# A change to a kernel

A Trainium2 kernel in raw Bass. Each change is traced through the code before it is run; then its result is given, and at the end why.

## The inputs

From the reference program:

~~~python
kernel_name = 'mk_prb_d1_jaxref_r8_3e673c'
~~~

The reference program's inputs, by name, type and shape:

~~~text
L0_attn_x: float32 [8, 512, 128]
L0_attn_ln_g: float32 [128]
L0_attn_ln_b: float32 [128]
L0_attn_combine_w: float32 [128, 256]
L0_attn_combine_b: float32 [128]
L0_attn_f_in_w: float32 [512, 128]
L0_attn_f_conv_w: float32 [256, 4]
L0_attn_f_conv_b: float32 [256]
L0_attn_f_x_w: float32 [40, 256]
L0_attn_f_dt_w: float32 [256, 8]
L0_attn_f_dt_b: float32 [256]
L0_attn_f_A_log: float32 [256, 16]
L0_attn_f_D: float32 [256]
L0_attn_f_out_w: float32 [128, 256]
L0_attn_b_in_w: float32 [512, 128]
L0_attn_b_conv_w: float32 [256, 4]
L0_attn_b_conv_b: float32 [256]
L0_attn_b_x_w: float32 [40, 256]
L0_attn_b_dt_w: float32 [256, 8]
L0_attn_b_dt_b: float32 [256]
L0_attn_b_A_log: float32 [256, 16]
L0_attn_b_D: float32 [256]
L0_attn_b_out_w: float32 [128, 256]
L0_ffn_router_w: float32 [8, 128]
L0_ffn_gate_w: float32 [8, 352, 128]
L0_ffn_up_w: float32 [8, 352, 128]
L0_ffn_down_w: float32 [8, 128, 352]
~~~

## The kernel

This version passes the check below. Parts that the changes do not touch are left out, as marked.

~~~python
from contextlib import ExitStack
import concourse.bass as bass
from concourse import mybir
F32 = mybir.dt.float32
I32 = mybir.dt.int32
U32 = mybir.dt.uint32
ALU = mybir.AluOpType
ACT = mybir.ActivationFunctionType
AX_X = mybir.AxisListType.X
P = 128
NB, L, H = 8, 512, 128
KB = L // P
NBLK = NB * KB
DI, DS, DR, NTAP = 256, 16, 8, 4
NDBC = DR + 2 * DS
G, DD = 4, 32
R = DS // G
J = DI // DD
RH = 2
NSTEP = J * R // RH
UNITS = 2 * NB
E, IF, IFP = 8, 352, 384
NCH = IFP // P
NTILE = NBLK + E - 1
# ... lines 25 to 30 stand in the diff
class Queue:
    def __init__(self, own):
        self.ops, self.own, self.met = [], own, {}
    def wait(self, *marks):
        for mark in marks:
            if mark is None:
                continue
            flow, value = mark
            if self.met.get(id(flow), 0) >= value:
                continue
            self.met[id(flow)] = value
            self.ops.append(lambda e, s=flow.sem, v=value: e.wait_ge(s, v))
    def run(self, fn, signal=True, flow=None, by=1):
        if not signal:
            self.ops.append(fn)
            return None
        flow = flow or self.own
        flow.value += by
        self.ops.append(lambda e: fn(e).then_inc(flow.sem, by))
        return flow, flow.value
# ... lines 51 to 58 stand in the diff
            return ctx.enter_context(nc.sbuf_tensor(name, shape, dt))
        def flow(name):
            return Flow(ctx.enter_context(nc.semaphore(name)))
        def dram(name, shape, dt=F32):
            return nc.dram_tensor(name, shape, dt, kind="Internal").ap()
        xn_d = dram("xn_scratch", (NBLK * P, H))
        xn2_d = dram("xn2_scratch", (NBLK * P, H))
        base_d = dram("base_scratch", (NBLK * P, H))
        attn_d = dram("attn_scratch", (NBLK * P, H))
        sorted_d = dram("sorted_tokens", (NTILE * P, H))
        ffn_d = dram("sorted_ffn", (NTILE * P, H))
        delta_d = dram("delta_scratch", (2, DD, J, L))
        du_d = dram("du_scratch", (2, DD, J, L))
        dbc_d = dram("dbc_scratch", (2, NDBC, L))
        def by_batch(t, b):
            return t.rearrange("(b k p) h -> b p k h", b=NB, p=P)[b]
        cst = sb("cst", [P, C_END])
        ones = sb("ones", [P, P])
        neg_half = sb("neg_half", [P, KB])
        w_in = sb("w_in", [P, 2, NTAP + 1, DI])
        w_x = sb("w_x", [P, 2, 2, NDBC])
        w_dt = sb("w_dt", [DR, 2, DI])
        diag_D = sb("diag_D", [P, 2, 2, P])
        w_out = sb("w_out", [P, 2, 2, H])
# ... lines 83 to 89 stand in the diff
        stats = sb("stats", [P, KB, 6])
        moments = sb("moments", [P, KB, 2])
        rstd = sb("rstd", [P, KB])
        rstd2 = sb("rstd2", [P, KB])
        xnT = sb("xnT", [P, L])
        xn2_in = sb("xn2_in", [P, KB, H])
        xpad = sb("xpad", [P, 2, L + 6])
        xi = sb("xi", [P, 2, 2, L])
        tmpA = sb("tmpA", [P, 2, L])
        tmpB = sb("tmpB", [P, 2, L])
# ... lines 100 to 111 stand in the diff
        base_in = sb("base_in", [P, KB, H])
        NW = 3
        gu_w = sb("gu_w", [P, NW, 2, IFP])
        dn_w = sb("dn_w", [P, NW, NCH, H])
        xs = sb("xs", [P, 2, H])
        xsT = sb("xsT", [P, 2, P])
        th_f = sb("th_f", [P, 2, IFP])
        act_f = sb("act_f", [P, 2, IFP])
        ys = sb("ys", [P, 2, H])
        fin = (xt, xn)
        attn_in = sb("attn_in", [P, 2, KB, H])
# ... lines 123 to 129 left out
        FB = [bank("front0"), bank("front1")]
        MB = bank("mixed")
        GB, UB, TB = bank("gate"), bank("up"), bank("turn")
        pe, act, dve, pool, sp = (Queue(flow("done_" + n)) for n in ("pe", "act", "dve", "pool", "sp"))
        fl = {}
        def dma(dst, src, name, k=0, q=None):
            key = f"dma_{name}{k}"
            if key not in fl:
                fl[key] = flow(key)
            return (q or sp).run(lambda e: e.dma_start(dst, src), flow=fl[key], by=16)
        t = {}
# ... lines 141 to 203 stand in the diff
                s = dve.run(lambda e, k=k: e.bn_stats(stats[:, k, :], src[:, k, :]))
            dve.wait(s)
            for k in range(KB):
                m = dve.run(lambda e, k=k: e.bn_aggr(moments[:, k, :], stats[:, k, :]))
            pool.wait(m, t["pow"])
            v = pool.run(lambda e: e.tensor_scalar(r[:, :], moments[:, :, 1], EPS, None, ALU.add))
            pool.wait(v)
            return pool.run(lambda e: e.tensor_tensor(r[:, :], r[:, :], neg_half[:, :], ALU.pow))
        def normalize(dst, src, r):
            for k in range(KB):
                m = dve.run(lambda e, k=k: e.tensor_scalar(
                    dst[:, k, :], src[:, k, :], moments[:, k, 0:1], r[:, k:k + 1], ALU.subtract, ALU.mult))
            return m
        def ln_load(c):
            sp.wait(t.get("xt free"))
            t["xt"] = dma(xt[:, :, :], by_batch(x, c), "xt")
        def ln_first(c):
            t["rstd"] = moments_of(xt, t["xt"], rstd)
        def ln_second(c):
# ... lines 223 to 233 stand in the diff
            t["xt free"] = dma(by_batch(base_d, c), xt[:, :, :], "baseout")
            t["base stored", c] = t["xt free"]
            pe.wait(t["xn"], t["cst"], t.get("TB free"))
            for k in range(KB):
                m = pe.run(lambda e, k=k: e.transpose(TB[:, k * P:(k + 1) * P], xn[:, k, :], ident))
            t["xn read"] = m
# ... lines 240 to 252 stand in the diff
            t["logits mm"] = m
            act.wait(m)
            t["TB free"] = act.run(lambda e: e.copy(
                logits[:, c * KB:(c + 1) * KB, :].rearrange("p k e -> p (k e)"), TB[:, 0:KB * E]))
            t["logits"] = t["TB free"]
        def batch_load(b):
# ... lines 259 to 276 stand in the diff
                    start=(k == 0), stop=(k == NTAP - 1)), signal=k == NTAP - 1)
            t["in", v, h] = m
        def z_proj(v, h):
            b, d = divmod(v, 2)
            pe.wait(t["FB free", 1 - h])
            t["z", v, h] = pe.run(lambda e: e.matmul(
                FB[1 - h][:, :], w_in[:, d, NTAP, h * P:(h + 1) * P], xpad[:, b % 2, 3:3 + L],
# ... lines 284 to 310 stand in the diff
            t["dbc mm"] = m
        def dbc_out(v):
            act.wait(t["dbc mm"], t.get("dbc stored"), t.get(("dt", v - 1, 1)))
            t["dbc"] = act.run(lambda e: e.copy(dbc[:, :], MB[0:NDBC, :]))
            t["MB free"] = t["dbc"]
            sp.wait(t["dbc"], t.get(("BC", v - 2)))
            t["dbc stored"] = dma(dbc_d[v % 2], dbc[:, :], "dbcout")
        def dt_proj(v):
            d = v % 2
            pe.wait(t["dbc"])
            for h in range(2):
# ... lines 322 to 342 stand in the diff
            for dst, row in ((B_rep, DR), (C_rep, DR + DS)):
# ... lines 344 to 369 stand in the diff
                                   .unsqueeze(0).broadcast_to([G, DD, 2 * L]), "pair", q % NP)
        def place(s):
            return s // 4, (s // 2) % 2, s % 2
        def decay(u, s):
            p, rh, jj = place(s)
            m, q, d = NSTEP * u + s, 4 * u + p, u % 2
            act.wait(t["pair", q], t["A"], t["dA0"], t.get(("scan", m - NA)))
            src = delta_rep[:, q % NP, jj, 1:L] if d == 0 else delta_rep[:, q % NP, jj, 0:L - 1]
            for r in range(RH):
                i = act.run(lambda e, r=r: e.activation(
                    dA[:, m % NA, r * L + 1:(r + 1) * L], src, ACT.Exp,
                    scale=A_sb[:, d, 2 * p + jj, RH * rh + r:RH * rh + r + 1]), signal=r == RH - 1)
            t["decay", m] = i
        def du_B(u, s):
            p, rh, jj = place(s)
            m, q = NSTEP * u + s, 4 * u + p
            dve.wait(t["pair", q], t["BC", u], t.get(("y mm", m - NH)), t["staging"])
            t["mult", m] = dve.run(lambda e: e.tensor_tensor(
                hs[:, m % NH, :].rearrange("p (r t) -> p r t", r=RH),
                du_rep[:, q % NP, jj, :].unsqueeze(1).broadcast_to([P, RH, L]),
                B_rep[:, u % 2, RH * rh:RH * rh + RH, :], ALU.mult))
            t["mult", u, s] = t["mult", m]
            t["du read", q] = t["mult", m]
        def scan(u, s):
            m, d, n = NSTEP * u + s, u % 2, RH * L
            dve.wait(t["mult", m], t["decay", m])
            a = dA[:, m % NA, 0:n] if d == 0 else dA[:, m % NA, 1:n + 1][:, ::-1]
            b = hs[:, m % NH, :] if d == 0 else hs[:, m % NH, :][:, ::-1]
            t["scan", m] = dve.run(lambda e: e.tensor_tensor_scan(b, a, b, 0.0, ALU.mult, ALU.add))
            t["pair used", 4 * u + s // 4] = t["scan", m]
        def times_C(u, s):
            p, rh, jj = place(s)
            m = NSTEP * u + s
            pool.wait(t["scan", m], t["BC", u])
            t["C mult", m] = pool.run(lambda e: e.tensor_tensor(
                hs[:, m % NH, :], hs[:, m % NH, :],
                C_rep[:, u % 2, RH * rh:RH * rh + RH, :].rearrange("p r t -> p (r t)"), ALU.mult))
            t["C mult", u, s] = t["C mult", m]
        def skip_mm(u, h):
            i = 2 * u + h
            pe.wait(t["xi", u, h], t["diag"], t.get(("gated", i - 2)))
            t["D mm", u] = pe.run(lambda e: e.matmul(Y[i % 2][:, :], diag_D[:, u % 2, h, :], xi[:, u % 2, h, :],
                                                     start=True, stop=False, skip_group_check=True))
        def sum_states(u, s):
            p, rh, jj = place(s)
            m, h = NSTEP * u + s, (2 * p) // 4
            pe.wait(t["C mult", m - 1], t["C mult", m])
            for r in range(RH):
                for w in range(2):
                    c = (2 * p + w) % 4
                    i = pe.run(lambda e, r=r, w=w, c=c: e.matmul(
                        Y[h][c * DD:(c + 1) * DD, :], sel, hs[:, (m - 1 + w) % NH, r * L:(r + 1) * L],
                        start=False, stop=(rh == 1 and r == RH - 1), skip_group_check=True),
                        signal=(r == RH - 1 and w == 1))
            t["y mm", m] = t["y mm", m - 1] = i
        def gate(u, h):
            m = NSTEP * u + 8 * h + 7
            dve.wait(t["y mm", m], t["zs", u, h], t.get(("out mm", u // 2 - 1)))
            t["gated", 2 * u + h] = dve.run(lambda e: e.tensor_tensor(
                yg[:, u % 2, h, :], Y[h][:, :], zs[:, u % 2, h, :], ALU.mult))
# ... lines 430 to 442 stand in the diff
            m = dve.run(lambda e: e.tensor_tensor(base_in[:, :, :].rearrange("p k h -> p (k h)"), MB[:, :],
                                                  base_in[:, :, :].rearrange("p k h -> p (k h)"), ALU.add))
            t["MB free"] = m
            sp.wait(m)
            t["attn stored"] = t["attn stored", b] = dma(by_batch(attn_d, b), base_in[:, :, :], "attnout")
        def scratch(i, n=NBLK * E):
            return gu_w[:, i // 3, :, :].rearrange("p a b -> p (a b)")[:, (i % 3) * 256:(i % 3) * 256 + n]
        def clear_sorted():
            sp.wait(t["sorted0"])
            flat = sorted_d.rearrange("(n p) h -> p n h", p=P)
            for n in range(0, NTILE, KB):
                w = min(KB, NTILE - n)
                t["sorted clear"] = dma(flat[:, n:n + w, :],
                                         act_f[:, :, :].rearrange("p a c -> p (a c)")[:, 0:w * H].rearrange(
                                             "p (n h) -> p n h", h=H), "clear")
        def route():
            one, val, pref, cnt, cum, tmp = (scratch(i) for i in range(6))
            ke = "p (k e) -> p k e"
            iota = cst[:, C_IOTA:C_IOTA + E].unsqueeze(1).broadcast_to([P, NBLK, E])
            best, low = small[:, 0:32], small[:, 32:64]
            def step(fn, *marks):
                dve.wait(*marks)
                m = dve.run(fn)
                dve.wait(m)
                return m
            step(lambda e: e.tensor_reduce(best, logits[:, :, :], AX_X, ALU.max), t["logits"], t["cst"])
            step(lambda e: e.tensor_tensor(val.rearrange(ke, e=E), logits[:, :, :],
                                           best.unsqueeze(2).broadcast_to([P, NBLK, E]), ALU.is_ge))
            step(lambda e: e.scalar_tensor_tensor(val.rearrange(ke, e=E), val.rearrange(ke, e=E), -float(E), iota,
                                                  ALU.mult, ALU.add))
            step(lambda e: e.tensor_reduce(low, val.rearrange(ke, e=E), AX_X, ALU.min))
            m = step(lambda e: e.tensor_tensor(one.rearrange("p (e k) -> p k e", e=E), val.rearrange(ke, e=E),
                                               low.unsqueeze(2).broadcast_to([P, NBLK, E]), ALU.is_equal))
            pe.wait(m, t["ones"], t["TB free"])
            pe.run(lambda e: e.matmul(TB[:, 0:256], tri, one, start=True, stop=True), signal=False)
            m = pe.run(lambda e: e.matmul(TB[:, 256:512], ones[:, :], one, start=True, stop=True))
            step(lambda e: e.tensor_copy(cnt, TB[:, 256:512]), m)
            t["TB free"] = step(lambda e: e.tensor_copy(pref, TB[:, 0:256]))
            step(lambda e: e.tensor_tensor_scan(cum, cst[:, C_NOTFIRST:C_NOTFIRST + 256], cnt, 0.0,
                                                ALU.mult, ALU.add))
            step(lambda e: e.tensor_tensor(pref, pref, cum, ALU.add))
            step(lambda e: e.tensor_tensor(pref, pref, cnt, ALU.subtract))
            total = cum.rearrange("p (e k) -> p e k", e=E)[:, :, NBLK - 1:NBLK].broadcast_to([P, E, NBLK])
            thr = cst[:, C_THR:C_THR + NBLK].unsqueeze(1).broadcast_to([P, E, NBLK])
            step(lambda e: e.tensor_tensor(tmp.rearrange("p (e k) -> p e k", e=E), total, thr, ALU.is_gt))
            ntile, end, first = small[:, 0:E], small[:, E:2 * E], small[:, 2 * E:3 * E]
            step(lambda e: e.tensor_reduce(ntile, tmp.rearrange("p (e k) -> p e k", e=E), AX_X, ALU.add))
            step(lambda e: e.tensor_tensor_scan(end, ones[:, 0:E], ntile, 0.0, ALU.mult, ALU.add), t["ones"])
            step(lambda e: e.tensor_tensor(first, end, ntile, ALU.subtract))
            step(lambda e: e.scalar_tensor_tensor(
                pref.rearrange("p (e k) -> p e k", e=E), first.unsqueeze(2).broadcast_to([P, E, NBLK]), float(P),
                pref.rearrange("p (e k) -> p e k", e=E), ALU.mult, ALU.add))
            step(lambda e: e.tensor_tensor(pref, pref, one, ALU.mult))
            step(lambda e: e.tensor_reduce(low, pref.rearrange("p (e k) -> p k e", e=E), AX_X, ALU.add))
            t["pos"] = step(lambda e: e.tensor_copy(pos_u[:, :], low))
            te = scratch(6, NTILE * E)
            step(lambda e: e.tensor_tensor(
                te.rearrange("p (n e) -> p n e", e=E), end.unsqueeze(1).broadcast_to([P, NTILE, E]),
# ... lines 501 to 504 left out
        def scatter(c):
            sp.wait(t["xn stored"], t.get(("scattered", c - 2)))
            src = attn_in[:, c % 2, :, :]
# ... lines 508 to 516 left out
        def expert_load(n):
            w = n % NW
            sp.wait(t["scattered", NB - 2], t["scattered", NB - 1], t["tile expert"], t.get(("down mm", n - NW)),
# ... lines 520 to 530 left out
        def expert_turn(n):
            pe.wait(t["xs", n], t["TB free"])
            t["turn xs", n] = pe.run(lambda e: e.transpose(TB[:, 0:P], xs[:, n % 2, :], ident))
        def expert_xT(n):
            act.wait(t["turn xs", n], t.get(("up mm", n - 2)))
            t["xsT", n] = act.run(lambda e: e.copy(xsT[:, n % 2, :], TB[:, 0:P]))
            t["TB free"] = t["xsT", n]
        def expert_up(n):
            w = n % NW
            pe.wait(t["xsT", n], t["weights", n], t.get(("acted", n - 1)))
            for a, dst in ((0, GB), (1, UB)):
                for c in range(NCH):
                    m = pe.run(lambda e, a=a, c=c, dst=dst: e.matmul(
                        dst[:, c * P:(c + 1) * P], gu_w[:, w, a, c * P:(c + 1) * P], xsT[:, n % 2, :],
                        start=True, stop=True), signal=c == NCH - 1)
                if a == 0:
                    t["gate mm", n] = m
            t["up mm", n] = m
        def expert_tanh(n):
            act.wait(t["gate mm", n], t.get(("acted", n - 2)))
            t["th_f", n] = act.run(lambda e: e.activation(th_f[:, n % 2, :], GB[:, 0:IFP], ACT.Tanh, scale=0.5))
        def expert_act(n):
            dve.wait(t["th_f", n], t.get(("down mm", n - 2)), t["sorted clear"])
            m = dve.run(lambda e: e.scalar_tensor_tensor(th_f[:, n % 2, :], th_f[:, n % 2, :], 1.0, GB[:, 0:IFP],
                                                         ALU.add, ALU.mult))
            dve.wait(m, t["up mm", n])
            t["acted", n] = dve.run(lambda e: e.scalar_tensor_tensor(
                act_f[:, n % 2, :], th_f[:, n % 2, :], 0.5, UB[:, 0:IFP], ALU.mult, ALU.mult))
        def expert_down(n):
            w = n % NW
            pe.wait(t["acted", n], t["TB free"])
            for c in range(NCH):
                m = pe.run(lambda e, c=c: e.matmul(TB[:, 0:H], act_f[:, n % 2, c * P:(c + 1) * P], dn_w[:, w, c, :],
                                                   start=(c == 0), stop=(c == NCH - 1)), signal=c == NCH - 1)
            t["down mm", n] = m
        def expert_out(n):
            act.wait(t["down mm", n], t.get(("ys stored", n - 2)))
            t["TB free"] = act.run(lambda e: e.copy(ys[:, n % 2, :], TB[:, 0:H]))
            sp.wait(t["TB free"])
            t["ys stored", n] = dma(ffn_d[n * P:(n + 1) * P, :], ys[:, n % 2, :], "ysout", n % 2)
        def gather(b):
            k2 = b % 2
            pool.wait(t["ys stored", NTILE - 2], t["ys stored", NTILE - 1], t.get(("out stored", b - 2)),
                      t["xt free"], t["xn stored"], t["xn read"])
            if ("gather", k2) not in fl:
                fl["gather", k2] = flow(f"dma_gather{k2}")
            for k in range(KB):
                t["gathered", b] = pool.run(lambda e, k=k: e.indirect_dma_start(
                    out=fin[k2][:, k, :], out_offset=None, in_=ffn_d,
                    in_offset=bass.IndirectOffsetOnAxis(ap=pos_u[:, b * KB + k:b * KB + k + 1], axis=0)),
                    flow=fl["gather", k2], by=16)
        def final_load(b):
            k2 = b % 2
            sp.wait(t["attn stored", b], t.get(("out stored", b - 2)), t["scattered", NB - 2 + k2])
            t["attn in", b] = dma(attn_in[:, k2, :, :], by_batch(attn_d, b), "attnin", k2)
        def final(b):
            k2 = b % 2
            dve.wait(t["attn in", b], t["gathered", b])
            m = dve.run(lambda e: e.tensor_tensor(fin[k2][:, :, :], fin[k2][:, :, :], attn_in[:, k2, :, :], ALU.add))
            sp.wait(m)
            t["out stored", b] = dma(by_batch(out, b), fin[k2][:, :, :], "out", k2)
        later = {}
# ... lines 593 to 616 stand in the diff
            at(s0 + 4, pair_load, u, 3)
# ... lines 618 to 672 stand in the diff
        block = ctx.enter_context(nc.Block())
        @block.sync
        def _(e):
            sp.play(e)
        @block.tensor
        def _(e):
            pe.play(e)
        @block.scalar
        def _(e):
# ... lines 682 to 688 left out
def shape_constants():
    import numpy as np
    c = np.zeros((P, C_END), np.float32)
    c[:, C_ID:C_ID + P] = np.eye(P)
    c[:, C_TRI:C_TRI + P] = np.triu(np.ones((P, P)), 1)
    c[:, C_SEL:C_SEL + DD] = np.tile(np.eye(DD), (G, 1))
    c[:, C_IOTA:C_IOTA + E] = np.arange(E)
    c[:, C_THR:C_THR + NBLK] = P * np.arange(NBLK)
    c[:, C_NOTFIRST:C_NOTFIRST + E * NBLK] = np.tile(np.arange(NBLK) > 0, E)
    c[:, C_TILE:C_TILE + NTILE] = np.arange(NTILE)
    return c
def kernel(**inputs):
    import numpy as np
    import concourse.bacc as bacc
    from concourse.bass_utils import run_bass_kernel_spmd
    a = {k: np.asarray(v) for k, v in inputs.items()}
    def both(name, lay):
        return np.ascontiguousarray(np.stack([lay(a[f"L0_attn_{d}_{name}"]) for d in "fb"]))
    def halves(v):
        return v.reshape(2, P).T
    gate_up = np.zeros((E, P, 2, IFP), np.float32)
    gate_up[:, :, 0, :IF] = a["L0_ffn_gate_w"].transpose(0, 2, 1)
    gate_up[:, :, 1, :IF] = a["L0_ffn_up_w"].transpose(0, 2, 1)
    down = np.zeros((E, IFP, H), np.float32)
# ... lines 713 to 731 stand in the diff
        "consts": shape_constants(),
    }
    nc = bacc.Bacc("TRN2", target_bir_lowering=False, num_devices=1)
    fed, args = {}, []
    for name, v in arrays.items():
        v = np.ascontiguousarray(v)
        fed["in_" + name] = v
        args.append(nc.dram_tensor("in_" + name, v.shape, mybir.dt.from_np(v.dtype), kind="ExternalInput").ap())
    out = nc.dram_tensor("out_0", (NBLK * P, H), F32, kind="ExternalOutput").ap()
    mamba_moe_kernel(nc, *args, out)
    r = run_bass_kernel_spmd(nc, [fed], core_ids=[0])
    return r.results[0]["out_0"].reshape(NB, L, H)
~~~

## The check

Each version is built for the chip and then run in the instruction-level simulator with its race detector on. The run must end, and the outputs must be finite and agree with the reference within bounds. A version can fail by a data race, a semaphore race, a deadlock, NaN or inf, wrong values, a read of memory that it has not written, or a refusal by the build. The simulator fills memory that was never written with NaN and refuses most reads of bytes that still belong to an earlier tile.

## Change 1, to the kernel above

~~~diff
--- before.py
+++ after.py
@@ -25,6 +25,7 @@
 EPS = 1e-5
 C_ID, C_TRI, C_SEL, C_IOTA, C_THR, C_NOTFIRST, C_TILE = 0, 128, 256, 288, 296, 328, 584
 C_END = C_TILE + NTILE
+NCOL = 14
 class Flow:
     def __init__(self, sem):
         self.sem, self.value = sem, 0
@@ -51,8 +52,8 @@
     def play(self, e):
         for op in self.ops:
             op(e)
-def mamba_moe_kernel(nc, x, in_wT, conv_wT, conv_b, x_wT, dt_wT, dt_b, A_log, Dp, out_w, comb_wT, comb_b,
-                     ln_g, ln_b, router_wT, gate_up, down, consts, out):
+def mamba_moe_kernel(nc, x, in_wT, conv_wT, x_wT, dt_wT, A_log, out_w, comb_wT, comb_b,
+                     col_vectors, router_wT, gate_up, down, consts, out):
     ctx = ExitStack()
     with ctx:
         def sb(name, shape, dt=F32):
@@ -83,7 +84,7 @@
         cols = sb("cols", [P, 16])
         A_sb = sb("A_sb", [P, 2, J, R])
         rw = sb("rw", [P, E])
-        comb_bias = sb("comb_bias", [P, H])
+        comb_bias = sb("comb_bias", [1, H])
         xt = sb("xt", [P, KB, H])
         xn = sb("xn", [P, KB, H])
         xn2 = sb("xn2", [P, KB, H])
@@ -100,12 +101,14 @@
         du = tmpB
         zs = sb("zs", [P, 2, 2, L])
         dbc = sb("dbc", [NDBC, L])
-        NP = 4
+        NP = 3
         delta_rep = sb("delta_rep", [P, NP, 2, L])
         du_rep = sb("du_rep", [P, NP, 2, L])
         B_rep = sb("B_rep", [P, 2, R, L])
         C_rep = sb("C_rep", [P, 2, R, L])
-        NA, NH, LEAD = 4, 6, 3
+        NA, NH, LEAD = 4, 8, 3
+        SUM_LAG = 1
+        LN_STEPS = 7
         dA = sb("dA", [P, NA, RH * L + 1])
         hs = sb("hs", [P, NH, RH * L])
         yg = sb("yg", [P, 2, 2, L])
@@ -141,63 +144,64 @@
         ident = cst[:, C_ID:C_ID + P]
         tri = cst[:, C_TRI:C_TRI + P]
         sel = cst[:, C_SEL:C_SEL + DD]
-        t["cst"] = dma(cst[:, :], consts, "w")
         cwb = delta_rep[:, :, :, :].rearrange("p a b c -> p (a b c)")[:, 0:2 * NTAP * DI].rearrange(
             "p (d k c) -> p d k c", d=2, k=NTAP)
         inw_t = du_rep[:, :, :, :].rearrange("p a b c -> p (a b c)")[:, 0:2 * 2 * DI].rearrange(
             "p (d c) -> p d c", d=2)
         outw_t = hs[:, 0, 0:2 * DI].rearrange("p (d c) -> p d c", d=2)
         combw_t = hs[:, 1, 0:2 * H].rearrange("p (d o) -> p d o", d=2)
-        for d in range(2):
-            dma(cwb[:, d, :, :], conv_wT[d].rearrange("k c -> (k c)").unsqueeze(0).broadcast_to([P, NTAP * DI]), "w")
-            dma(inw_t[:, d, :], in_wT[d], "w")
-            dma(w_x[:, d, :, :], x_wT[d], "w")
-            dma(w_dt[:, d, :], dt_wT[d], "w")
-            dma(cols[:, 2 * d:2 * d + 2], conv_b[d], "w")
-            dma(cols[:, 4 + 2 * d:6 + 2 * d], dt_b[d], "w")
-            dma(cols[:, 8 + 2 * d:10 + 2 * d], Dp[d], "w")
-            dma(A_sb[:, d, :, :], A_log[d], "w")
-            dma(outw_t[:, d, :], out_w[d], "w")
-            dma(combw_t[:, d, :], comb_wT[:, d, :], "w")
-        dma(cols[:, 12:13], ln_g, "w")
-        dma(cols[:, 13:14], ln_b, "w")
-        dma(rw[:, :], router_wT, "w")
-        weights_in = dma(comb_bias[:, :], comb_b.broadcast_to([P, H]), "w")
+        t["xt"] = dma(xt[:, :, :], by_batch(x, 0), "xt")
+        dma(cwb.rearrange("p d k c -> p (d k c)"), conv_wT.unsqueeze(0).broadcast_to([P, 2 * NTAP * DI]), "wfront")
+        dma(inw_t, in_wT, "wfront")
+        dma(cols[:, 0:NCOL], col_vectors, "wfront")
+        t["cst"] = front_weights_in = dma(cst[:, :], consts, "wfront")
+        dma(w_x[:, :, :, :], x_wT, "w", q=act)
+        dma(w_dt[:, :, :], dt_wT, "w", q=act)
+        dma(A_sb[:, :, :, :], A_log, "w", q=act)
+        dma(outw_t, out_w, "w", q=act)
+        dma(combw_t, comb_wT, "w", q=act)
+        dma(rw[:, :], router_wT, "w", q=act)
+        weights_in = dma(comb_bias[:, :], comb_b, "w", q=act)
         def conv_bias(d, h):
             return cols[:, 2 * d + h:2 * d + h + 1]
         def dt_bias(d, h):
             return cols[:, 4 + 2 * d + h:5 + 2 * d + h]
         t["ones"] = dve.run(lambda e: e.memset(ones[:, :], 1.0))
         t["pow"] = dve.run(lambda e: e.memset(neg_half[:, :], -0.5))
-        t["xpad0"] = dve.run(lambda e: e.memset(xpad[:, :, :], 0.0))
-        t["dA0"] = dve.run(lambda e: e.memset(dA[:, :, :], 0.0))
-        t["sorted0"] = dve.run(lambda e: e.memset(act_f[:, :, :], 0.0))
-        dve.wait(weights_in)
-        for d in range(2):
-            t["w_in"] = dve.run(lambda e, d=d: e.scalar_tensor_tensor(
-                w_in[:, d, 0:NTAP, :], inw_t[:, d, 0:DI].unsqueeze(1).broadcast_to([P, NTAP, DI]), 0.5,
-                cwb[:, d, :, :], ALU.mult, ALU.mult))
-            t["w_in"] = dve.run(lambda e, d=d: e.tensor_scalar(
-                w_in[:, d, NTAP, :], inw_t[:, d, DI:2 * DI], 0.5, None, ALU.mult))
-            for h in range(2):
-                t["diag"] = dve.run(lambda e, d=d, h=h: e.tensor_scalar(
-                    diag_D[:, d, h, :], ident, cols[:, 8 + 2 * d + h:9 + 2 * d + h], None, ALU.mult))
-        t["conv_bias"] = dve.run(lambda e: e.tensor_scalar(cols[:, 0:4], cols[:, 0:4], 0.5, None, ALU.mult))
-        act.wait(weights_in)
-        a1 = act.run(lambda e: e.activation(A_sb[:, :, :, :], A_sb[:, :, :, :], ACT.Exp))
-        dve.wait(a1)
-        t["A"] = dve.run(lambda e: e.tensor_scalar(A_sb[:, :, :, :], A_sb[:, :, :, :], -1.0, None, ALU.mult))
-        pe.wait(weights_in)
-        for d in range(2):
-            for h in range(2):
-                m = pe.run(lambda e, d=d, h=h: e.matmul(
-                    MB[:, (2 * d + h) * H:(2 * d + h + 1) * H], outw_t[:, d, h * P:(h + 1) * P],
-                    combw_t[:, d, :], start=True, stop=True))
-        dve.wait(m)
-        t["w_out"] = dve.run(lambda e: e.tensor_copy(
-            w_out[:, :, :, :].rearrange("p d h o -> p (d h o)"), MB[:, :]))
-        t["MB free"] = t["w_out"]
-        t["staging"] = t["w_out"]
+        dve.run(lambda e: e.memset(xpad[:, :, 0:NTAP - 1], 0.0), signal=False)
+        t["xpad0"] = dve.run(lambda e: e.memset(xpad[:, :, L + NTAP - 1:], 0.0))
+        t["dA0"] = dve.run(lambda e: e.memset(dA[:, :, 0:RH * L + 1:L], 0.0))
+        t["sorted0"] = pool.run(lambda e: e.memset(act_f[:, :, :], 0.0))
+        def prepare_front():
+            dve.wait(front_weights_in)
+            for d in range(2):
+                t["w_in"] = dve.run(lambda e, d=d: e.scalar_tensor_tensor(
+                    w_in[:, d, 0:NTAP, :], inw_t[:, d, 0:DI].unsqueeze(1).broadcast_to([P, NTAP, DI]), 0.5,
+                    cwb[:, d, :, :], ALU.mult, ALU.mult))
+                t["w_in"] = dve.run(lambda e, d=d: e.tensor_scalar(
+                    w_in[:, d, NTAP, :], inw_t[:, d, DI:2 * DI], 0.5, None, ALU.mult))
+            t["conv_bias"] = dve.run(lambda e: e.tensor_scalar(cols[:, 0:4], cols[:, 0:4], 0.5, None, ALU.mult))
+        def prepare_A():
+            act.wait(weights_in)
+            m = act.run(lambda e: e.activation(A_sb[:, :, :, :], A_sb[:, :, :, :], ACT.Exp))
+            act.wait(m)
+            t["A"] = act.run(lambda e: e.mul(A_sb[:, :, :, :], A_sb[:, :, :, :], -1.0))
+        def prepare_rest():
+            dve.wait(front_weights_in)
+            for d in range(2):
+                for h in range(2):
+                    t["diag"] = dve.run(lambda e, d=d, h=h: e.tensor_scalar(
+                        diag_D[:, d, h, :], ident, cols[:, 8 + 2 * d + h:9 + 2 * d + h], None, ALU.mult))
+            pe.wait(weights_in, t["MB free"])
+            for d in range(2):
+                for h in range(2):
+                    m = pe.run(lambda e, d=d, h=h: e.matmul(
+                        MB[:, (2 * d + h) * H:(2 * d + h + 1) * H], outw_t[:, d, h * P:(h + 1) * P],
+                        combw_t[:, d, :], start=True, stop=True))
+            dve.wait(m)
+            t["w_out"] = dve.run(lambda e: e.tensor_copy(
+                w_out[:, :, :, :].rearrange("p d h o -> p (d h o)"), MB[:, :]))
+            t["MB free"] = t["staging"] = t["w_out"]
         def moments_of(src, mark, r):
             dve.wait(mark)
             for k in range(KB):
@@ -223,11 +227,8 @@
             dve.wait(t["rstd"], t.get("xn stored"), t.get("xn read"))
             t["xn"] = normalize(xn, xt, rstd)
             t["rstd2"] = moments_of(xn, t["xn"], rstd2)
-            pool.wait(t["xn"], weights_in)
-            b1 = pool.run(lambda e: e.tensor_tensor(xt[:, :, :], xt[:, :, :], xn[:, :, :], ALU.add))
-            pool.wait(b1)
-            t["base"] = pool.run(lambda e: e.tensor_tensor(
-                xt[:, :, :], xt[:, :, :], comb_bias[:, :].unsqueeze(1).broadcast_to([P, KB, H]), ALU.add))
+            pool.wait(t["xn"])
+            t["base"] = pool.run(lambda e: e.tensor_tensor(xt[:, :, :], xt[:, :, :], xn[:, :, :], ALU.add))
             sp.wait(t["xn"])
             t["xn stored"] = dma(by_batch(xn_d, c), xn[:, :, :], "xnout")
             sp.wait(t["base"])
@@ -240,13 +241,14 @@
             act.wait(m, t.get("logits mm"))
             t["xnT"] = act.run(lambda e: e.copy(xnT[:, :], TB[:, :]))
         def ln_third(c):
-            dve.wait(t["rstd2"], t.get("xn2 stored"))
+            dve.wait(t["rstd2"], t.get("xn2 stored"), t.get("xn2 turned"))
             m = normalize(xn2, xn, rstd2)
             t["xn read"] = m
             sp.wait(m)
             t["xn2 stored"] = dma(by_batch(xn2_d, c), xn2[:, :, :], "xn2out")
             t["xn2 in dram", c] = t["xn2 stored"]
-            pe.wait(t["xnT"])
+            t["xn2"] = m
+            pe.wait(t["xnT"], weights_in)
             for k in range(KB):
                 m = pe.run(lambda e, k=k: e.matmul(TB[:, k * E:(k + 1) * E], xnT[:, k * P:(k + 1) * P], rw[:, :],
                                                    start=True, stop=True))
@@ -259,18 +261,19 @@
             sp.wait(t["xn2 in dram", b], t.get("xn2_in free"))
             t["xn2_in"] = dma(xn2_in[:, :, :], by_batch(xn2_d, b), "xn2in")
         def batch_turn(b):
-            pe.wait(t["xn2_in"], t["cst"], t.get(("FB free", 0)))
+            src = xn2_in if b else xn2
+            pe.wait(t["xn2_in"] if b else t["xn2"], t["cst"], t.get(("FB free", 0)))
             for k in range(KB):
-                m = pe.run(lambda e, k=k: e.transpose(FB[0][:, k * P:(k + 1) * P], xn2_in[:, k, :], ident))
-            t["xn2_in free"] = m
-            act.wait(m, t["xpad0"], weights_in, t.get(("in proj", 2 * b - 3)))
+                m = pe.run(lambda e, k=k: e.transpose(FB[0][:, k * P:(k + 1) * P], src[:, k, :], ident))
+            t["xn2_in free" if b else "xn2 turned"] = m
+            act.wait(m, t["xpad0"], front_weights_in, t.get(("in proj", 2 * b - 3)))
             t["xpad", b] = act.run(lambda e: e.activation(
                 xpad[:, b % 2, 3:3 + L], FB[0][:, :], ACT.Identity, scale=cols[:, 12:13], bias=cols[:, 13:14]))
             t["FB free", 0] = t["xpad", b]
-        def in_proj(v, h):
+        def in_proj(v, h, part=None):
             b, d = divmod(v, 2)
             pe.wait(t["xpad", b], t["w_in"], t.get(("FB free", 1 - h)))
-            for k in range(NTAP):
+            for k in range(NTAP) if part is None else range(2 * part, 2 * part + 2):
                 at = k if d == 0 else 2 * (NTAP - 1) - k
                 m = pe.run(lambda e, k=k, at=at: e.matmul(
                     FB[1 - h][:, :], w_in[:, d, k, h * P:(h + 1) * P], xpad[:, b % 2, at:at + L],
@@ -284,27 +287,27 @@
                 start=True, stop=True))
             t["in proj", v] = t["z", v, h]
         def xi_act(v, h):
-            act.wait(t["in", v, h], t["conv_bias"], t.get(("delta stored", v - 1)), t.get(("du made", v - 1)))
+            act.wait(t["in", v, h], t["conv_bias"], t.get(("du stored", v - 1, h)))
             act.run(lambda e: e.activation(tmpA[:, h, :], FB[1 - h][:, :], ACT.Identity,
                                            bias=conv_bias(v % 2, h)), signal=False)
             t["th", v, h] = act.run(lambda e: e.activation(tmpB[:, h, :], FB[1 - h][:, :], ACT.Tanh,
                                                            bias=conv_bias(v % 2, h)))
             t["FB free", 1 - h] = t["th", v, h]
         def xi_mul(v, h):
-            dve.wait(t["th", v, h], t.get(("D mm", v - 2)), t.get(("du made", v - 1)))
+            dve.wait(t["th", v, h], t.get(("D mm", v - 2)), t.get(("du made", v - 2)))
             t["xi", v, h] = dve.run(lambda e: e.scalar_tensor_tensor(
                 xi[:, v % 2, h, :], tmpB[:, h, :], 1.0, tmpA[:, h, :], ALU.add, ALU.mult))
         def z_act(v, h):
             act.wait(t["z", v, h], t["xi", v, h])
             t["thz", v, h] = act.run(lambda e: e.activation(tmpB[:, h, :], FB[1 - h][:, :], ACT.Tanh))
         def z_mul(v, h):
-            dve.wait(t["thz", v, h])
+            dve.wait(t["thz", v, h], t.get(("gated", 2 * (v - 2) + h)))
             t["zs", v, h] = dve.run(lambda e: e.scalar_tensor_tensor(
                 zs[:, v % 2, h, :], tmpB[:, h, :], 1.0, FB[1 - h][:, :], ALU.add, ALU.mult))
             t["FB free", 1 - h] = t["zs", v, h]
         def x_proj(v):
             d = v % 2
-            pe.wait(t["xi", v, 0], t["xi", v, 1], weights_in, t["MB free"])
+            pe.wait(t["xi", v, 0], t["xi", v, 1], weights_in, t.get("MB free"))
             for h in range(2):
                 m = pe.run(lambda e, h=h: e.matmul(MB[0:NDBC, :], w_x[:, d, h, :], xi[:, v % 2, h, :],
                                                    start=(h == 0), stop=(h == 1)), signal=h == 1)
@@ -322,21 +325,18 @@
                 pe.wait(t["FB free", 1 - h])
                 t["dt", v, h] = pe.run(lambda e, h=h: e.matmul(
                     FB[1 - h][:, :], w_dt[:, d, h * P:(h + 1) * P], dbc[0:DR, :], start=True, stop=True))
-        def softplus_max(v):
+        def softplus(v):
             for h in range(2):
-                dve.wait(t["dt", v, h], t["xi", v, h])
-                t["m", v, h] = dve.run(lambda e, h=h: e.tensor_scalar(
-                    tmpA[:, h, :], FB[1 - h][:, :], dt_bias(v % 2, h), 0.0, ALU.add, ALU.max))
-        def softplus_log(v):
-            for h in range(2):
-                act.wait(t["m", v, h], t["zs", v, h])
-                m = act.run(lambda e, h=h: e.activation(tmpB[:, h, :], FB[1 - h][:, :], ACT.Abs,
-                                                        bias=dt_bias(v % 2, h)))
-                t["FB free", 1 - h] = m
+                act.wait(t["dt", v, h], t["xi", v, h], t["zs", v, h])
+                act.run(lambda e, h=h: e.activation(tmpA[:, h, :], FB[1 - h][:, :], ACT.Relu,
+                                                    bias=dt_bias(v % 2, h)), signal=False)
+                m = t["FB free", 1 - h] = act.run(lambda e, h=h: e.activation(
+                    tmpB[:, h, :], FB[1 - h][:, :], ACT.Abs, bias=dt_bias(v % 2, h)))
             act.wait(m)
             m = act.run(lambda e: e.activation(tmpB[:, :, :], tmpB[:, :, :], ACT.Exp, scale=-1.0))
             act.wait(m)
-            t["log", v] = act.run(lambda e: e.activation(tmpB[:, :, :], tmpB[:, :, :], ACT.Ln, bias=1.0))
+            for h in range(2):
+                t["log", v, h] = act.run(lambda e, h=h: e.activation(tmpB[:, h, :], tmpB[:, h, :], ACT.Ln, bias=1.0))
         def BC_load(v):
             k = v % 2
             sp.wait(t["dbc stored"], t.get(("mult", v - 2, NSTEP - 1)), t.get(("C mult", v - 2, NSTEP - 1)))
@@ -344,26 +344,23 @@
                 t["BC", v] = dma(dst[:, k, :, :].rearrange("p r t -> p (r t)"),
                                  dbc_d[k, row:row + DS, :].rearrange("(g r) t -> g (r t)", g=G)
                                  .unsqueeze(1).broadcast_to([G, DD, R * L]), "bc", k)
-        def delta_out(v):
-            k = v % 2
-            pool.wait(t["log", v])
-            t["delta", v] = pool.run(lambda e: e.tensor_tensor(tmpA[:, :, :], tmpA[:, :, :], tmpB[:, :, :],
-                                                               ALU.add))
-            pool.wait(t["delta", v], t["xi", v, 0], t["xi", v, 1], t.get(("du stored", v - 1)))
-            t["du made", v] = pool.run(lambda e: e.tensor_tensor(du[:, :, :], tmpA[:, :, :], xi[:, k, :, :],
-                                                                 ALU.mult))
-            sp.wait(t["delta", v], t.get(("pair", 4 * (v - 2) + 3)))
+        def delta_out(v, eng=None):
+            eng, k = eng or pool, v % 2
             for h in range(2):
-                t["delta stored", v] = dma(
-                    delta_d[k].rearrange("e j t -> j e t")[4 * h:4 * h + 4], tmpA[:, h, :], "dout")
-            sp.wait(t["du made", v])
-            for h in range(2):
-                t["du stored", v] = dma(
-                    du_d[k].rearrange("e j t -> j e t")[4 * h:4 * h + 4], du[:, h, :], "dout")
-            t["delta stored", v] = t["du stored", v]
+                eng.wait(t["log", v, h])
+                t["delta", v, h] = eng.run(lambda e, h=h: e.tensor_tensor(
+                    tmpA[:, h, :], tmpA[:, h, :], tmpB[:, h, :], ALU.add))
+                eng.wait(t["delta", v, h], t["xi", v, h])
+                t["du made", v] = eng.run(lambda e, h=h: e.tensor_tensor(
+                    du[:, h, :], tmpA[:, h, :], xi[:, k, h, :], ALU.mult))
+                sp.wait(t["delta", v, h], t.get(("pair", 4 * (v - 2) + 3)))
+                dma(delta_d[k].rearrange("e j t -> j e t")[4 * h:4 * h + 4], tmpA[:, h, :], "dout", h)
+                sp.wait(t["du made", v])
+                t["du stored", v, h] = dma(
+                    du_d[k].rearrange("e j t -> j e t")[4 * h:4 * h + 4], du[:, h, :], "dout", h)
         def pair_load(v, p):
             k, q = v % 2, 4 * v + p
-            sp.wait(t["du stored", v], t.get(("pair used", q - NP)), t["staging"], t["w_in"])
+            sp.wait(t["du stored", v, p // 2], t.get(("pair used", q - NP)), t["w_in"])
             for dst, src in ((delta_rep, delta_d), (du_rep, du_d)):
                 t["pair", q] = dma(dst[:, q % NP, :, :].rearrange("p j t -> p (j t)"),
                                    src[k, :, 2 * p:2 * p + 2, :].rearrange("e j t -> e (j t)")
@@ -430,13 +427,14 @@
         def base_load(b):
             sp.wait(t["base stored", b], t.get("attn stored"))
             t["base in"] = dma(base_in[:, :, :], by_batch(base_d, b), "basein")
-        def out_mm(b):
-            pe.wait(t["gated", 4 * b + 1], t["gated", 4 * b + 3], t["w_out"], t["MB free"])
-            for k in range(KB):
-                for i in range(4):
-                    m = pe.run(lambda e, k=k, i=i: e.matmul(
-                        MB[:, k * H:(k + 1) * H], yg[:, i // 2, i % 2, k * P:(k + 1) * P],
-                        w_out[:, i // 2, i % 2, :], start=(i == 0), stop=(i == 3)), signal=(k == KB - 1 and i == 3))
+        def out_mm(b, k):
+            pe.wait(t["gated", 4 * b + 1], t["gated", 4 * b + 3], t["w_out"], t["ones"], t["MB free"])
+            for i in range(4):
+                pe.run(lambda e, i=i: e.matmul(
+                    MB[:, k * H:(k + 1) * H], yg[:, i // 2, i % 2, k * P:(k + 1) * P],
+                    w_out[:, i // 2, i % 2, :], start=(i == 0), stop=False), signal=False)
+            m = pe.run(lambda e: e.matmul(MB[:, k * H:(k + 1) * H], ones[0:1, :], comb_bias[:, :],
+                                          start=False, stop=True))
             t["out mm", b] = m
         def out_add(b):
             dve.wait(t["out mm", b], t["base in"])
@@ -593,24 +591,32 @@
         def at(step, fn, *a):
             later.setdefault(step, []).append((fn, a))
         def front(v, s0=None):
-            plan = [(-5, batch_turn, v // 2)] if v % 2 == 0 else []
-            plan += [(-4, in_proj, v, 0), (-3, in_proj, v, 1), (-2, xi_act, v, 0), (-1, xi_act, v, 1),
-                     (0, z_proj, v, 0), (1, xi_mul, v, 0), (1, xi_mul, v, 1), (1, z_proj, v, 1),
-                     (2, z_act, v, 0), (3, z_act, v, 1), (2, x_proj, v), (4, z_mul, v, 0), (4, z_mul, v, 1),
-                     (4, dbc_out, v), (5, dt_proj, v), (5, BC_load, v), (6, softplus_max, v),
-                     (7, softplus_log, v), (8, delta_out, v), (10, pair_load, v, 0), (12, pair_load, v, 1)]
+            plan = [(-8, batch_turn, v // 2)] if v % 2 == 0 else []
+            plan += [(-7, in_proj, v, 0, 0), (-6, in_proj, v, 0, 1), (-5, in_proj, v, 1, 0), (-4, in_proj, v, 1, 1),
+                     (-4, xi_act, v, 0), (-2, xi_act, v, 1), (-2, xi_mul, v, 0), (0, xi_mul, v, 1),
+                     (-2, z_proj, v, 0), (0, z_proj, v, 1), (0, z_act, v, 0), (2, z_act, v, 1),
+                     (1, x_proj, v), (2, z_mul, v, 0), (3, z_mul, v, 1), (3, dbc_out, v),
+                     (4, dt_proj, v), (5, BC_load, v), (6, softplus, v), (8, delta_out, v),
+                     (10, pair_load, v, 0), (12, pair_load, v, 1)]
             for k, fn, *a in sorted(plan, key=lambda x: x[0]):
                 if s0 is None:
-                    fn(*a)
+                    fn(*a, *([dve] if fn is delta_out else []))
                 else:
                     at(max(0, s0 + k), fn, *a)
-        ln_load(0)
         ln_first(0)
         ln_second(0)
+        prepare_front()
         ln_third(0)
-        batch_load(0)
+        prepare_A()
         front(0)
+        prepare_rest()
         clear_sorted()
+        for c in range(1, NB):
+            s0 = LN_STEPS * (c - 1) - 2
+            at(max(0, s0), ln_load, c)
+            at(s0 + 3, ln_first, c)
+            at(s0 + 5, ln_second, c)
+            at(s0 + 7, ln_third, c)
         for u in range(UNITS):
             s0 = NSTEP * u
             at(s0, pair_load, u, 2)
@@ -618,55 +624,51 @@
             if u + 1 < UNITS:
                 front(u + 1, s0)
                 if u % 2 == 0 and u + 2 < UNITS:
-                    at(s0 + 9, batch_load, (u + 2) // 2)
-            at(s0 + 10, gate, u, 0)
-            at(s0 + NSTEP + 2, gate, u, 1)
+                    at(s0 + 6, batch_load, (u + 2) // 2)
+            at(s0 + 12, gate, u, 0)
+            at(s0 + NSTEP + 3, gate, u, 1)
             if u % 2 == 1:
                 at(s0 + NSTEP - 2, base_load, u // 2)
-                at(s0 + NSTEP + 7, out_mm, u // 2)
-                at(s0 + NSTEP + 9, out_add, u // 2)
-        for c in range(1, NB):
-            s0 = 8 * (c - 1)
-            at(s0, ln_load, c)
-            at(s0 + 2, ln_first, c)
-            at(s0 + 4, ln_second, c)
-            at(s0 + 7, ln_third, c)
-        r0 = 8 * (NB - 1) + 2
+                for k in range(KB):
+                    at(s0 + NSTEP + 5 + k, out_mm, u // 2, k)
+                at(s0 + NSTEP + 10, out_add, u // 2)
+        r0 = LN_STEPS * (NB - 1) + 2
         at(r0, route)
         for c in range(NB):
             at(r0 + 2 + 2 * c, scatter, c)
-        f0, gap = r0 + 24, 3
+        f0, gap = r0 + 20, 3
         for n in range(NTILE):
             s0 = f0 + gap * n
-            for k, fn in ((0, expert_load), (3, expert_turn), (4, expert_xT), (5, expert_up), (6, expert_tanh),
-                          (7, expert_act), (8, expert_down), (9, expert_out)):
+            for k, fn in ((0, expert_load), (3, expert_turn), (4, expert_xT), (4, expert_up), (6, expert_tanh),
+                          (8, expert_act), (9, expert_down), (9, expert_out)):
                 at(s0 + k, fn, n)
         g0 = f0 + gap * NTILE + 10
         last = UNITS * NSTEP
         for b in range(NB):
-            s0 = max(g0 + 4 * b, NSTEP * (2 * b + 2) + 9)
+            s0 = max(g0 + 4 * b, NSTEP * (2 * b + 2) + 12)
             at(s0, gather, b)
             at(s0, final_load, b)
-            at(s0 + 3, final, b)
+            at(s0 + 5, final, b)
         for m in range(LEAD):
             decay(0, m)
         du_B(0, 0)
         m = 0
-        while m < last or any(k >= m for k in later):
+        while m < last + SUM_LAG or any(k >= m for k in later):
             if m + LEAD < last:
                 decay(*divmod(m + LEAD, NSTEP))
             for fn, a in later.get(m, ()):
                 fn(*a)
             if m < last:
                 u, s = divmod(m, NSTEP)
-                if s % 8 == 0:
-                    skip_mm(u, s // 8)
                 if m + 1 < last:
                     du_B(*divmod(m + 1, NSTEP))
                 scan(u, s)
                 times_C(u, s)
-                if s % 2:
-                    sum_states(u, s)
+            if m >= SUM_LAG and (m - SUM_LAG) % 2 and m - SUM_LAG < last:
+                u, s = divmod(m - SUM_LAG, NSTEP)
+                if s % 8 == 1:
+                    skip_mm(u, s // 8)
+                sum_states(u, s)
             m += 1
         for name, f in list(fl.items()):
             sp.wait((f, f.value))
@@ -713,19 +715,18 @@
     down[:, :IF] = a["L0_ffn_down_w"].transpose(0, 2, 1)
     arrays = {
         "x": a["L0_attn_x"].reshape(NBLK * P, H),
-        "in_wT": both("in_w", lambda w: w.T),
-        "conv_wT": both("conv_w", lambda w: w.T),
-        "conv_b": both("conv_b", halves),
-        "x_wT": both("x_w", lambda w: w.T.reshape(2, P, NDBC).transpose(1, 0, 2)),
-        "dt_wT": both("dt_w", lambda w: w.T),
-        "dt_b": both("dt_b", halves),
-        "A_log": both("A_log", lambda w: w.reshape(J, DD, G, R).transpose(2, 1, 0, 3).reshape(P, J, R)),
-        "Dp": both("D", halves),
-        "out_w": both("out_w", lambda w: w),
+        "in_wT": both("in_w", lambda w: w.T).transpose(1, 0, 2),
+        "conv_wT": both("conv_w", lambda w: w.T).reshape(2 * NTAP * DI),
+        "x_wT": both("x_w", lambda w: w.T.reshape(2, P, NDBC).transpose(1, 0, 2)).transpose(1, 0, 2, 3),
+        "dt_wT": both("dt_w", lambda w: w.T).transpose(1, 0, 2),
+        "A_log": both("A_log", lambda w: w.reshape(J, DD, G, R).transpose(2, 1, 0, 3).reshape(P, J, R))
+        .transpose(1, 0, 2, 3),
+        "out_w": both("out_w", lambda w: w).transpose(1, 0, 2),
         "comb_wT": a["L0_attn_combine_w"].T.reshape(2, P, H).transpose(1, 0, 2),
         "comb_b": a["L0_attn_combine_b"].reshape(1, H),
-        "ln_g": a["L0_attn_ln_g"].reshape(P, 1),
-        "ln_b": a["L0_attn_ln_b"].reshape(P, 1),
+        "col_vectors": np.concatenate(
+            [both(n, halves).transpose(1, 0, 2).reshape(P, 4) for n in ("conv_b", "dt_b", "D")]
+            + [a["L0_attn_ln_g"].reshape(P, 1), a["L0_attn_ln_b"].reshape(P, 1)], axis=1),
         "router_wT": a["L0_ffn_router_w"].T,
         "gate_up": gate_up.reshape(E, P, 2 * IFP),
         "down": down.reshape(E, NCH, P, H).transpose(0, 2, 1, 3).reshape(E, P, NCH * H),
~~~

### Trace

1. The diff in order.
 - Constants: `NCOL`. The signature merges biases and gains into `col_vectors`.
 - `comb_bias` becomes `[1, H]`. `NP` goes 4 to 3, `NH` 6 to 8; `SUM_LAG`, `LN_STEPS` are new.
 - Weight DMAs split into `wfront` (sp) and `w` (act). Memsets shrink; `act_f` is cleared on pool. Preparation is split into `prepare_front/A/rest`.
 - `ln_second` drops the bias add, `ln_third` gains `xn2 turned`, and `batch_turn(0)` reads `xn2`.
 - `in_proj` splits in two. `xi_act`, `xi_mul`, `z_mul` waits change. `softplus` moves to act; `delta_out` works per half.
 - `out_mm` runs per k with a ones-row matmul. All step offsets are rescheduled, expert stages included.
 - The host arrays are repacked.

2. Space. `delta_rep` and `du_rep` each lose 2·512·4 = 4 KiB per partition, 8 KiB together. `hs` gains 2·1024·4 = 8 KiB. The change is neutral. Staging: `cwb` needs 2048 of 3072 floats and `inw_t` needs 1024, so both fit.

3. Are the smaller memsets enough? `dA[:, :, 0:1025:512]` clears columns 0, 512, 1024. `decay` writes 1..511 and 513..1023. The forward scan reads 0..1023 and the reverse one 1..1024, all written. `xpad` clears 0..2 and 515..517, and `batch_turn` writes 3..514. Covered.

4. Do the weight marks cover their DMAs? `front_weights_in` is the total of `wfront`, and `weights_in` the total of `w`. Only full totals are waited on, which suits the Trainium skill's DMA page: an intermediate count does not say which bytes have landed. `pair_load` waits `t["w_in"]`, the last DVE read of both stages. `du_B` waits `t["staging"]`, set in `prepare_rest` before the first `du_B(0, 0)`.

5. Does `NP = 3` leave a `t.get(("pair used", q - NP))` empty? The last scan of pair q is emitted at step 4q+3.
 - `pair_load(u,2)` at 16u needs pair 4u-1, last scan 16u-1.
 - `pair_load(u,3)` at 16u+4 needs 4u, last scan 16u+3.
 - `pair_load(u+1,0)` at 16u+10 needs 4u+1, last scan 16u+7.
 - `pair_load(u+1,1)` at 16u+12 needs 4u+2, last scan 16u+11.
 All marks are present. The first decay of pair 4u+2 is emitted at 16u+5, after its load at 16u.

6. The lag. `sum_states` for odd m is emitted at m+1. `du_B(m+1)` at step m needs `y mm` m-7, emitted by step m-5. `skip_mm(u+1,0)` at 16u+18 follows `gate(u,0)` at 16u+12; `skip_mm(u+1,1)` at 16u+26 follows `gate(u,1)` at 16u+19. `z_mul(u+2,1)` also falls on 16u+19, but `gate(u,1)` was registered in the earlier iteration, so it runs first. Sound.

7. Front buffers. `xi_act(v,h)` waits `du stored` (v-1,h). That flow counts both the delta and the du store of half h, so tmpA and tmpB are free. `softplus` waits `xi` and `zs` before overwriting them. `pair_load` needs j = 2p, 2p+1, which half p//2 stored. `in_proj` part 0 leaves `t["in"]` at None, and part 1 fills it before `xi_act` at -4; for v=1 every negative offset clamps to step 0 with the sorted order kept. No gap here.

8. Output and LN. `out_mm` for odd u is emitted at 16u+21..24, between `dbc_out` at 16u+19 and `x_proj` at 16u+33, and `out_add` comes at 26. The ones[0:1] by comb_bias matmul adds the bias to every row with start=False, in a region opened just before. LN c=1: load 0, first 1, second 3, third 5; `batch_load(1)` at 6 finds its mark. `ln_third(7)` is at 47 and `route` at 51.

9. Expert stages, gap 3, with the step relative to f0. Tile n: turn 3n+3, xT 3n+4, up 3n+4, tanh 3n+6, act 3n+8, down and out 3n+9. TB: down(n), out(n), turn(n+2) share step 3n+9 and are registered in that order, so `TB free` is right.

10. GB and UB. `expert_up` has `pe.wait(t["xsT", n], t["weights", n], t.get(("acted", n - 1)))`. When is that mark made? `expert_act(n-1)` is emitted at 3(n-1)+8 = 3n+5, but up(n) at 3n+4. So `t.get` returns None, and `Queue.wait` skips it through `if mark is None: continue`. In the old table act was at 7, giving 3n+4, and up at 5, giving 3n+5, so the mark existed.
 Tile 1: up(1) is emitted at f0+7 and act(0) at f0+8. A middle tile, 20: up at 64, act(19) at 65. The last, 38: up at 118, act(37) at 119. The mark is missing for every n ≥ 1.

11. Does another wait order up(n) after act(n-1)? PE's latest down before up(n) is down(n-2) at 3n+3, which waits only `acted` n-2. `xsT` n comes from act, whose queue already holds tanh(n-1) at 3n+3; that protects only the tanh read of GB. `xs` n and `weights` n come from `expert_load(n)` at 3n, emitted before act(n-1), so they cannot carry its mark. `TB free` leads to out(n-2) and xT(n), neither of which follows act(n-1). Nothing orders it.

12. The accesses in conflict: DVE act(n-1) reads `GB[:, 0:IFP]`, then `UB[:, 0:IFP]`, while PE up(n) writes 384 columns of both with start=True. They use the same bytes and banks on two engines. The Trainium skill's PSUM page says TensorE and VectorE on one bank and quadrant at once is a collision, and that a semaphore must guard it. `act(n-1)` waits only `th_f` n-1, `up mm` n-1 and down marks, so the other direction is unguarded as well.

13. The neighbouring marks hold: `acted` n-2 for tanh(n) at 3n+2 < 3n+6; `up mm` n-2 for xT(n) at 3n-2; `down mm` n-2 for act at 3n+3. Gather at g0 = f0+127 follows out(38) at f0+123.

14. Weighing. No step points to a build refusal or a hang. The lost `acted` mark leaves two engines unordered on GB and UB for 38 tiles, on any timing. Wrong values could follow from the overwritten gate and up results, but the race detector should meet the unordered pair first. A data race is expected.

Verdict before the run: it fails with a data race (chance of passing: 4 in 100).

### Result

The version failed with a data race.

~~~text
PsumBankConflict: PSUM bank conflict (core 0): PE WRITE(gate) and the earlier DVE READ(gate) both use PSUM bank 5, partitions 0-31, and nothing orders them: the earlier instruction is DVE instruction #428 and engine PE is only synchronized with DVE instructions through #424.
Prior Instruction I-6167 : DVE TensorScalarPtr wait:S[dma_clear0]>=160 out=[dt.float32@th_f_set:[[768, 128], [1, 384]]] in=[dt.float32@th_f_set:[[768, 128], [1, 384]], 1, dt.float32@gate_set:[[512, 128], [1, 384]]] op0=AluOpType.add reverse0=False op1=AluOpType.mult reverse1=False apply_transpose=False is_tensor_scalar_addr=False is_scalar_tensor_tensor=True is_tensor_tensor_scan=False negate_second_output=False  update:S[done_dve]++1
Current Instruction I-2502 :  PE Matmult wait:S[dma_experts1]>=32 out=[dt.float32@gate_set:[[512, 128], [1, 128]]] in=[dt.float32@xsT_set+128:[[256, 128], [1, 128]], dt.float32@gu_w_set+768:[[2304, 128], [1, 128]]] start_tensor_calc=True stop_tensor_calc=True tile_size=(128, 128) tile_position=(0, 0) 
~~~

## Trying a fix

Step 10 found this fault. Its missing `acted` mark is the order absent from the message: PE's write of `gate`, tile 1 by `dma_experts1`, against DVE instruction #428, the read in `expert_act(0)`, while PE is synchronized only through #424.

~~~diff
--- before.py
+++ after.py
@@ -640,5 +640,5 @@
         for n in range(NTILE):
             s0 = f0 + gap * n
-            for k, fn in ((0, expert_load), (3, expert_turn), (4, expert_xT), (4, expert_up), (6, expert_tanh),
+            for k, fn in ((0, expert_load), (3, expert_turn), (4, expert_xT), (5, expert_up), (6, expert_tanh),
                           (8, expert_act), (9, expert_down), (9, expert_out)):
                 at(s0 + k, fn, n)
~~~

With `expert_up` at offset 5, both act(n-1) and up(n) fall on step 3n+5, and tile n-1 is registered first, so `acted` exists for every n from 1. One mark guards GB and UB. Up still precedes tanh at 3n+6, and act(n-1) waits only on earlier PE work, so no cycle appears. Space is unchanged. The remaining risk is a later fault in the gather or final stages, which the first error hid; their printed marks hold. Chance of passing: 90 in 100.

The patched version passed the check.

The pass confirms that `expert_up` at offset 5 closes the race in the simulator; the patched version was not run on a chip. It cures the fault and gives up the one-step-earlier emission of `expert_up`. `expert_act` at 7 would also restore the mark, unrun. The forecast's "act(n-1) waits only on earlier PE work" is false: `expert_act` also waits `t["th_f", n]`, from the scalar engine, and `t["sorted clear"]`, from a DMA.

## Why change 1 failed

The rule is in the queue code: `t.get` is resolved while the queues are being built, so a mark made later gives no wait. Before the change act(n-1) fell one step before up(n), which protected both banks. By the Trainium skill's PSUM page, TensorE writing and VectorE reading one bank and quadrant at once raises `PSUM_COLLISION`. A chip could be harmed, depending on timing (not run).

The trace in hindsight. The verdict before the run was right. Steps 10 and 11 decided it, and the message confirms the GB pair. The same missing mark left UB unordered too, but the message does not name that pair.

Step 12 is false in one detail: act(n-1) "waits only `th_f` n-1, `up mm` n-1 and down marks". It also waits `t["sorted clear"]` and the intermediate mark `m`. The finding stands. Step 11 has a similar slip: down(n-2) does not wait "only `acted` n-2", because `expert_down` also waits `t["TB free"]`, which comes from xT(n-1) and does not carry act(n-1). Step 1 overstates with "All step offsets are rescheduled": `pair_load` at 10 and 12, `expert_load` at 0 and `expert_turn` at 3 are among those that stay.

The recounted schedule numbers in steps 5 to 9 and 13 agree with the code. The pass of the patched version supports those closed checks in the simulator only, and it showed no second fault.

To carry over. When a change shifts emission steps in a schedule whose waits use `t.get`, recompute for each consumer that the producer of its mark is still emitted earlier, registration order within one step included. For a key made once, as `acted` n-1 is, a late mark silently removes the wait; for a reused key, such as `TB free`, it leaves an older mark in its place. Either is a fault where nothing else orders the two accesses.
